# A change to a kernel

A Trainium2 kernel in raw Bass. Each change is traced through the code before it is run; then its result is given, and at the end why.

## The inputs

From the reference program:

~~~python
kernel_name = 'mk_decoder_preln_d2_seqx_r4_0a6ac5'
~~~

The reference program's inputs, by name, type and shape:

~~~text
x: float32 [8, 512, 256]
ctx_1024: float32 [8, 64, 256]
mask_BxSxS2_ff0: float32 [8, 512, 64]
L0_attn_w_attn: float32 [768, 256]
L0_attn_w_proj: float32 [256, 256]
L0_xattn_wq: float32 [256, 256]
L0_xattn_bq: float32 [256]
L0_xattn_wk: float32 [256, 256]
L0_xattn_bk: float32 [256]
L0_xattn_wv: float32 [256, 256]
L0_xattn_bv: float32 [256]
L0_xattn_wo: float32 [256, 256]
L0_xattn_bo: float32 [256]
L0_ffn_w_router: float32 [256]
L0_ffn_W_qkv: float32 [768, 256]
L0_ffn_W_out: float32 [256, 256]
L0_ffn_g1: float32 [256]
L0_ffn_g2: float32 [256]
L0_ffn_W1: float32 [682, 256]
L0_ffn_W2: float32 [682, 256]
L0_ffn_W3: float32 [256, 682]
L1_attn_qkv_w: float32 [768, 256]
L1_attn_proj_w: float32 [256, 256]
L1_attn_proj_b: float32 [256]
L1_attn_q_norm_w: float32 [16]
L1_attn_k_norm_w: float32 [16]
L1_xattn_WQ_w: float32 [256, 256]
L1_xattn_WQ_b: float32 [256]
L1_xattn_WK_w: float32 [256, 256]
L1_xattn_WK_b: float32 [256]
L1_xattn_WV_w: float32 [256, 256]
L1_xattn_WV_b: float32 [256]
L1_xattn_WO_w: float32 [256, 256]
L1_xattn_WO_b: float32 [256]
L1_ffn_w_up: float32 [8, 1024, 256]
L1_ffn_w_down: float32 [8, 256, 1024]
L1_ffn_b_up: float32 [8, 1024]
L1_ffn_b_down: float32 [8, 256]
L1_ffn_w_router: float32 [8, 256]
~~~

## The kernel

This version passes the check below. Parts that the changes do not touch are left out, as marked.

~~~python
from contextlib import ExitStack
import numpy as np
import concourse.bass as bass
from concourse import mybir
F32 = mybir.dt.float32
BF16 = mybir.dt.bfloat16
I32 = mybir.dt.int32
U32 = mybir.dt.uint32
ALU = mybir.AluOpType
ACT = mybir.ActivationFunctionType
AX = mybir.AxisListType.X
P = 128
B, S, D, H = 8, 512, 256, 16
HD = D // H
TT = S // P
KD = D // P
NG, GH = 4, 4
SPLITS = 6
ROWS = SPLITS * HD
# ... lines 20 to 33 left out
def make_constants(nc, c):
    made = nc.alloc_semaphore("constants_made")
    with nc.Block() as block:
        @block.gpsimd
        def _(pool):
# ... lines 39 to 50 left out
            view = c.head_ones[:].rearrange("p (h d) -> p h d", d=HD)
            pool.affine_select(out=view, in_=view, compare_op=ALU.is_ge, fill=0.0, base=0,
                               pattern=[[-HD, P // HD], [0, HD]], channel_multiplier=1).then_inc(made, 1)
            pool.wait_ge(made, 9)
            pool.affine_select(out=view, in_=view, compare_op=ALU.is_ge, fill=0.0, base=HD - 1,
                               pattern=[[HD, P // HD], [0, HD]], channel_multiplier=-1).then_inc(made, 1)
# ... lines 57 to 59 left out
def self_attention(nc, c, name, w_qk, w_v, w_o, causal, norm_weights=None, x_in=None, out_bias=None):
# ... lines 61 to 67 left out
    with ExitStack() as ctx:
        def sb(what, shape, dt=F32):
            return ctx.enter_context(nc.sbuf_tensor(f"{name}_{what}", shape, dt))
# ... lines 71 to 84 left out
        values = sb("values", [P, 2, TT, H, 32])
# ... lines 86 to 89 left out
        probs = sb("probs", [P, 8, S])
# ... lines 91 to 107 left out
        general = ps("general", [P, 2, S])
        max_ps = ps("max_ps", [P, 2, S])
        score_ps = ps("score_ps", [P, 3, S])
        out_ps = ps("out_ps", [P, S])
        ready, loaded, scaled = sem("ready"), sem("loaded"), sem("scaled")
# ... lines 113 to 166 left out
        def bank(*what):
            return place[what] % 2
# ... lines 169 to 174 left out
        with nc.Block() as block:
            @block.sync
            def _(sp):
# ... lines 178 to 197 left out
                def stack(b, g):
# ... lines 199 to 201 left out
                    rows = slice((g % 2) * 64, (g % 2) * 64 + 64)
                    for stk, item, which in ((q_stack, 2 * half, Q_PART), (k_stack, 2 * half + 1, K_PART)):
                        for r, part in enumerate(which):
                            sp.dma_start(stk[HD * r:HD * r + HD, GH * g:GH * g + GH, :],
                                         scratch[item, rows, part, :].rearrange("(h d) t -> d h t", d=HD)
# ... lines 207 to 234 left out
            def _(pool):
                pool.memset(values[:, :, :, :, HD:], 1.0).then_inc(ready, 1)
                pool.wait_ge(ready, 1)
                pool.memset(k_stack[SHIFT:KROWS], 1.0).then_inc(ready, 1)
                pool.wait_ge(ready, 2)
                if norm:
                    pool.memset(rms_eps[:], 1e-6).then_inc(ready, 1)
                if causal:
                    pool.memset(later[:, 0:S - P], 0.0).then_inc(ready, 1)
                    pool.tensor_copy(later[:, S - P:S], c.causal_qk[:]).then_inc(ready, 1)
                pool.wait_ge(loaded, 16 * LOADS)
                if norm:
                    pool.tensor_scalar(gains[:, 0:1], gains[:, 0:1], HD ** -0.5, None, ALU.mult).then_inc(scaled, 1)
                else:
                    pool.tensor_scalar(wqk[:, :, 0:D], wqk[:, :, 0:D], HD ** -0.5, None, ALU.mult).then_inc(scaled, 1)
# ... lines 250 to 324 left out
            def _(act):
                act.preload_act_table_set("natural_log_exp_and_others")
                act.wait_ge(ready, 4 if causal else 3)
# ... lines 328 to 339 left out
                def mean_square(b, i):
                    act.wait_ge(ss_full, 4 * b + i + 1)
                    wait(act, qk_normed, 4 * b + i - 1)
                    act.activation(log_ms[:, i % 2], general[:, bank("s", b, i)], ACT.Ln, bias=rms_eps[:], scale=1.0 / HD).then_inc(ss_log, 1)
# ... lines 344 to 360 left out
                def copy_out(n):
                    act.wait_ge(pv_done, 4 * n + 4)
                    wait(act, ot_full, n - 1)
                    act.activation(o_raw[:, n % 2], out_ps[:], ACT.Copy).then_inc(o_copied, 1)
# ... lines 365 to 368 left out
                def exponentials(n, i):
# ... lines 370 to 374 left out
                    act.activation(probs[:, i % 8, 0:w], score_ps[:, (16 * n + i) % 3, 0:w], ACT.Exp).then_inc(exp_done, 1)
# ... lines 376 to 461 left out
            def _(dve):
# ... lines 463 to 488 left out
                def valued(b, t):
                    dve.wait_ge(v_full, 2 * b + t + 1)
                    wait(dve, pv_done, 16 * (b - 1))
                    dve.tensor_copy(values[:, b % 2, 2 * t:2 * t + 2, :, 0:HD],
                                    general[:, bank("v", b, t)].rearrange("p (t h d) -> p t h d", t=2, d=HD)).then_inc(v_copied, 1)
# ... lines 494 to 506 left out
                def normalise(n):
# ... lines 508 to 511 left out
                    dve.reciprocal(r_sums[:], turned[:, :, :, HD]).then_inc(sums_inverted, 1)
                    dve.wait_ge(sums_inverted, n + 1)
                    wait(dve, ob_full, 2 * (b - 1) + g // 2 + 1)
                    dve.tensor_tensor(o_tok[:, :, 64 * g:64 * g + 64].rearrange("p t (h d) -> p t h d", d=HD), turned[:, :, :, 0:HD],
                                      r_sums[:].unsqueeze(3).to_broadcast([P, TT, GH, HD]), ALU.mult).then_inc(o_done, 1)
# ... lines 517 to 561 left out
                dve.wait_ge(ready, 4 if causal else 3)
# ... lines 563 to 594 left out
            def _(pe):
# ... lines 596 to 669 left out
                def with_values(n, j):
# ... lines 671 to 676 left out
                    for h in range(GH):
                        last = pe.matmul(out_ps[32 * h:32 * h + 32, S - w:S], values[:, b % 2, j, GH * g + h], probs[:, (4 * j + h) % 8, 0:w],
                                         start=(j == 0), stop=(j == TT - 1), tile_position=(0, 32 * h))
# ... lines 680 to 682 left out
                pe.wait_ge(ready, 4 if causal else 3)
# ... lines 684 to 693 left out
                    b, g = n // NG, n % NG
                    for j in range(TT):
                        for h in range(GH):
                            i = GH * j + h
                            score_tile(n, i)
                            if n + 2 < N:
                                max_tile(n + 2, i)
                            if h == 1 and (n, j) != (0, 0):
                                with_values(*((n, j - 1) if j else (n - 1, TT - 1)))
                        for use in chunk(b, g, j):
                            side_work(*use)
                with_values(N - 1, TT - 1)
                for use in closing:
                    side_work(*use)
    nc.clear_and_free_semaphores(made)
    nc.all_engine_barrier()
def cross_attention(nc, c, name, w_q, w_k, w_v, w_o, bias_q, bias_k, bias_v, bias_o, ctx_t, ctx_twice, mask=None):
    masked = mask is not None
    made = []
    S2 = ctx_t.shape[1] // B
    NP = H // 2
    SETS = NP // 2
    def sem(what):
        s = nc.alloc_semaphore(f"{name}_{what}")
        made.append(s)
        return s
    with ExitStack() as ctx:
        def sb(what, shape, dt=F32):
            return ctx.enter_context(nc.sbuf_tensor(f"{name}_{what}", shape, dt))
        def ps(what, shape, dt=F32):
            return ctx.enter_context(nc.psum_tensor(f"{name}_{what}", shape, dt))
        wq, wk, wv, wo = (sb(what, [P, KD, D]) for what in ("wq", "wk", "wv", "wo"))
        bias = sb("bias", [P, 4])
        bias_row, out_bias = sb("bias_row", [P, D]), sb("out_bias", [P, D])
        ctx_all = sb("ctx_all", [P, KD, S])
        ctx_one = sb("ctx_one", [P, 2, KD, P])
        k_all = sb("k_all", [P, KD, B * S2])
        k_blocks = sb("k_blocks", [P, 2, 2, 8, S2])
        stats = sb("stats", [P, TT, 6])
        mean_var = sb("mean_var", [P, TT, 2])
        var_eps = sb("var_eps", [P, TT])
        rstd = sb("rstd", [P, TT])
# ... lines 736 to 742 stand in the diff
        o_raw = sb("o_raw", [P, 2, 4, S])
        r_sums = sb("r_sums", [P, 2, H])
        o_norm = sb("o_norm", [P, TT, D])
        oT = sb("oT", [P, KD, S])
        if masked:
            mask_in = sb("mask_in", [P, 2, TT, S2])
            with_mask = sb("with_mask", [P, 2, 2, 4, S2])
        general = ps("general", [P, 2, S])
        max_ps = ps("max_ps", [P, 2, S])
        score_ps = ps("score_ps", [P, 2, S])
        out_ps = ps("out_ps", [P, 2, S])
        ready, scaled = sem("ready"), sem("scaled")
        k_loaded, q_loaded, rest_loaded = sem("k_loaded"), sem("q_loaded"), sem("rest_loaded")
        ctx_loaded = [sem(f"ctx_loaded{i}") for i in range(2)]
        ln_stats, ln_aggr, ln_eps, ln_rstd, ln_done = (sem(s) for s in ("ln_stats", "ln_aggr", "ln_eps", "ln_rstd", "ln_done"))
        xt_full, xt_copied, q_full, q_copied = (sem(s) for s in ("xt_full", "xt_copied", "q_full", "q_copied"))
        k_full, k_copied, k_blocked = sem("k_full"), sem("k_copied"), sem("k_blocked")
        v_full, v_half, v_copied = sem("v_full"), sem("v_half"), sem("v_copied")
        max_full, max_read, shifted = sem("max_full"), sem("max_read"), sem("shifted")
        score_full, exp_done = sem("score_full"), sem("exp_done")
        pv_full, o_copied, ot_full, sums_inverted, o_done = (sem(s) for s in ("pv_full", "o_copied", "ot_full", "sums_inverted", "o_done"))
        ob_full, ob_copied, e_full, x_biased, x_done = (sem(s) for s in ("ob_full", "ob_copied", "e_full", "x_biased", "x_done"))
        if masked:
            mask_loaded = [sem(f"mask_loaded{i}") for i in range(2)]
            mask_added = sem("mask_added")
        def quarter(b, s):
            work = []
            if s == 0:
                if b >= 2:
                    work += [("e", b - 2, 0), ("e", b - 2, 1)]
                if b + 2 < B:
                    work += [("xt", b + 2, 0), ("xt", b + 2, 1)]
            if s == 1:
                if b >= 1:
                    work += [("ot", b - 1, 0), ("ot", b - 1, 1)]
                if b + 2 < B:
                    work += [("q", b + 2, 0)]
            if s == 2:
                if b >= 1:
                    work += [("ot", b - 1, 2), ("ot", b - 1, 3)]
                if b + 2 < B:
                    work += [("q", b + 2, 1)]
# ... lines 785 to 797 left out
        def bank(*use):
            return place[use] % 2
# ... lines 800 to 802 left out
        with nc.Block() as block:
            @block.sync
            def _(sp):
                sp.dma_start(ctx_all[:], ctx_t.rearrange("(k p) n -> p k n", p=P)).then_inc(k_loaded, 16)
                sp.dma_start(wk[:], w_k.rearrange("(k p) n -> p k n", p=P)).then_inc(k_loaded, 16)
                sp.dma_start(bias[:, 0:2], bias_k).then_inc(k_loaded, 16)
                sp.dma_start(wq[:], w_q.rearrange("(k p) n -> p k n", p=P)).then_inc(q_loaded, 16)
                sp.dma_start(bias[:, 2:4], bias_q).then_inc(q_loaded, 16)
                for dst, src in ((wv, w_v), (wo, w_o)):
                    sp.dma_start(dst[:], src.rearrange("(k p) n -> p k n", p=P)).then_inc(rest_loaded, 16)
                sp.dma_start(bias_row[:], bias_v).then_inc(rest_loaded, 16)
                sp.dma_start(out_bias[:], bias_o).then_inc(rest_loaded, 16)
                for b in range(B):
                    wait(sp, v_full, b - 1)
                    sp.dma_start(ctx_one[:, b % 2], ctx_twice[b].rearrange("k p n -> p k n")).then_inc(ctx_loaded[b % 2], 16)
                    if masked:
                        wait(sp, shifted, 2 * (b - 1))
                        sp.dma_start(mask_in[:, b % 2], mask[b].rearrange("(t p) k -> p t k", p=P)).then_inc(mask_loaded[b % 2], 16)
            @block.gpsimd
            def _(pool):
                own_head = c.head_ones[:].rearrange("p (h d) -> p h d", d=HD)[:, :, 0:1].to_broadcast([P, 8, S2])
                def inverse_deviation(b):
                    pool.wait_ge(ln_aggr, TT * b + TT)
                    wait(pool, ln_done, TT * b)
                    pool.tensor_scalar(var_eps[:], mean_var[:, :, 1], 1e-5, None, ALU.add).then_inc(ln_eps, 1)
                    pool.wait_ge(ln_eps, b + 1)
                    pool.tensor_tensor(rstd[:], var_eps[:], c.minus_half[:, 0:TT], ALU.pow).then_inc(ln_rstd, 1)
                def spread_keys(b):
                    pool.wait_ge(k_copied, 2)
                    wait(pool, score_full, SETS * (b - 1))
                    for half in range(2):
                        keys = k_all[:, half, S2 * b:S2 * b + S2].unsqueeze(1).to_broadcast([P, 8, S2])
                        pool.tensor_tensor(k_blocks[:, b % 2, half], keys, own_head, ALU.mult).then_inc(k_blocked, 1)
                def shift(b, half):
                    pool.wait_ge(max_read, 4 * b + 2 * half + 2)
                    wait(pool, score_full, SETS * (b - 1) + 2 * half + 2 if b else 0)
                    least = neg_max[:, b % 2, :, 8 * half:8 * half + 8].unsqueeze(3).to_broadcast([P, TT, 8, S2])
                    if masked:
                        own = mask_in[:, b % 2].unsqueeze(2).to_broadcast([P, TT, 8, S2])
                        pool.tensor_tensor(shifts[:, half], least, own, ALU.add).then_inc(shifted, 1)
                    else:
                        pool.tensor_copy(shifts[:, half], least).then_inc(shifted, 1)
                def add_bias(b):
# ... lines 846 to 852 stand in the diff
                inverse_deviation(1)
                shift(0, 0)
                shift(0, 1)
                spread_keys(1)
                pool.wait_ge(rest_loaded, 16 * 4)
                add_bias(0)
                for b in range(B):
                    if b + 2 < B:
                        inverse_deviation(b + 2)
                    if b + 1 < B:
                        shift(b + 1, 0)
                        add_bias(b + 1)
                        shift(b + 1, 1)
                    if b + 2 < B:
                        spread_keys(b + 2)
            @block.scalar
            def _(act):
                act.preload_act_table_set("natural_log_exp_and_others")
                def transposed(b, k):
                    act.wait_ge(xt_full, 2 * b + k + 1)
                    wait(act, q_full, 2 * b)
                    act.activation(xnT[:, k], general[:, bank("xt", b, k)], ACT.Copy).then_inc(xt_copied, 1)
                def queries(b, i):
                    act.wait_ge(q_full, 2 * b + i + 1)
                    wait(act, score_full, SETS * (b - 2))
                    act.activation(q[:, b % 3, i], general[:, bank("q", b, i)], ACT.Identity, bias=bias[:, 2 + i:3 + i],
                                   scale=HD ** -0.5).then_inc(q_copied, 1)
                def exponentials(b, s):
                    act.wait_ge(score_full, SETS * b + s + 1)
                    wait(act, pv_full, 2 * (b - 1) + s // 2 + 1 if b else 0)
                    act.activation(probs[:, 2 * s:2 * s + 2], score_ps[:], ACT.Exp).then_inc(exp_done, 1)
                def copy_out(b, half):
                    act.wait_ge(pv_full, 2 * b + half + 1)
                    wait(act, ot_full, TT * (b - 1))
                    act.activation(o_raw[:, b % 2, 2 * half:2 * half + 2], out_ps[:], ACT.Copy).then_inc(o_copied, 1)
                def turned_back(b, k):
                    act.wait_ge(ob_full, 2 * b + k + 1)
                    wait(act, e_full, 2 * b)
                    act.activation(oT[:, k], general[:, bank("ob", b, k)], ACT.Copy).then_inc(ob_copied, 1)
                transposed(0, 0)
                transposed(0, 1)
                act.wait_ge(k_loaded, 16 * 3)
# ... lines 895 to 902 left out
                queries(1, 0)
                queries(1, 1)
                for b in range(B):
                    next2 = b + 2 < B
                    exponentials(b, 0)
                    if b >= 1:
                        copy_out(b - 1, 1)
                    if next2:
                        transposed(b + 2, 0)
                        transposed(b + 2, 1)
                    exponentials(b, 1)
                    if next2:
                        queries(b + 2, 0)
                    exponentials(b, 2)
                    copy_out(b, 0)
                    if next2:
                        queries(b + 2, 1)
                    exponentials(b, 3)
                    if b >= 1:
                        turned_back(b - 1, 0)
                        turned_back(b - 1, 1)
                copy_out(B - 1, 1)
                turned_back(B - 1, 0)
                turned_back(B - 1, 1)
            @block.vector
            def _(dve):
                def statistics(b):
                    wait(dve, ln_aggr, TT * b)
                    for t in range(TT):
                        dve.bn_stats(stats[:, t], c.x[:, b, t]).then_inc(ln_stats, 1)
                    wait(dve, ln_eps, b)
                    wait(dve, ln_done, TT * b)
                    for t in range(TT):
                        dve.wait_ge(ln_stats, TT * b + t + 1)
                        dve.bn_aggr(mean_var[:, t], stats[:, t]).then_inc(ln_aggr, 1)
                def layer_norm(b):
                    dve.wait_ge(ln_rstd, b + 1)
                    wait(dve, xt_full, 2 * b)
                    for t in range(TT):
                        dve.tensor_scalar(xn[:, t], c.x[:, b, t], mean_var[:, t, 0:1], rstd[:, t:t + 1],
                                          ALU.subtract, ALU.mult).then_inc(ln_done, 1)
                def valued(b):
                    dve.wait_ge(v_full, b + 1)
# ... lines 946 to 953 stand in the diff
                    dve.wait_ge(max_full, 4 * b + n + 1)
                    wait(dve, shifted, 2 * (b - 1))
                    least = neg_max[:, b % 2, 2 * pair:2 * pair + 2, 8 * half:8 * half + 8].rearrange("p t (r h) -> p r t h", r=2)
                    found = max_ps[:].rearrange("p r (t h k) -> p r t h k", t=2, k=S2)
                    if masked:
                        if n == 0:
                            dve.wait_ge(mask_loaded[b % 2], 16 * (b // 2) + 16)
                        wait(dve, max_read, 4 * b + n)
                        for r in range(2):
                            own = mask_in[:, b % 2, 2 * pair:2 * pair + 2].unsqueeze(2).to_broadcast([P, 2, 4, S2])
                            dve.tensor_tensor(with_mask[:, r], found[:, r], own, ALU.add).then_inc(mask_added, 1)
                        dve.wait_ge(mask_added, 2 * (4 * b + n) + 2)
                        found = with_mask[:]
                    dve.tensor_reduce(least, found, AX, ALU.max, negate=True).then_inc(max_read, 1)
                def normalise(b, t):
                    n = TT * b + t
                    dve.wait_ge(ot_full, n + 1)
                    wait(dve, o_done, n - 1)
                    heads = general[:, bank("ot", b, t)].rearrange("p (h d) -> p h d", d=32)
                    dve.reciprocal(r_sums[:, t % 2], heads[:, :, HD]).then_inc(sums_inverted, 1)
                    dve.wait_ge(sums_inverted, n + 1)
                    wait(dve, ob_full, 2 * b)
                    dve.tensor_tensor(o_norm[:, t].rearrange("p (h d) -> p h d", d=HD), heads[:, :, 0:HD],
                                      r_sums[:, t % 2].unsqueeze(2).to_broadcast([P, H, HD]), ALU.mult).then_inc(o_done, 1)
                def add(b, t):
                    dve.wait_ge(x_biased, b + 1)
                    dve.wait_ge(e_full, 2 * b + t + 1)
                    dst = c.x[:, b, 2 * t:2 * t + 2]
                    dve.tensor_tensor(dst, general[:, bank("e", b, t)].rearrange("p (t d) -> p t d", t=2), dst, ALU.add).then_inc(x_done, 1)
                statistics(0)
# ... lines 984 to 990 stand in the diff
                    maxima(0, n)
                for b in range(B):
                    more, next2 = b + 1 < B, b + 2 < B
                    if next2:
                        statistics(b + 2)
                        layer_norm(b + 2)
                    if more:
                        maxima(b + 1, 0)
                    if b >= 2:
                        add(b - 2, 0)
                        add(b - 2, 1)
                    if more:
                        maxima(b + 1, 1)
                    if b >= 1:
                        normalise(b - 1, 0)
                        normalise(b - 1, 1)
                    if more:
                        maxima(b + 1, 2)
                    if b >= 1:
                        normalise(b - 1, 2)
                        normalise(b - 1, 3)
                    if more:
                        maxima(b + 1, 3)
                        valued(b + 1)
                add(B - 2, 0)
                add(B - 2, 1)
                for t in range(TT):
                    normalise(B - 1, t)
                add(B - 1, 0)
                add(B - 1, 1)
                dve.wait_ge(x_done, 2 * B)
            @block.tensor
            def _(pe):
                def turn(b, k):
                    pe.wait_ge(ln_done, TT * b + TT)
                    for t in range(TT):
                        last = pe.transpose(general[:, bank("xt", b, k), P * t:P * t + P], xn[:, t, P * k:P * k + P], c.ident[:])
                    last.then_inc(xt_full, 1)
                def keys(b, i):
                    pe.wait_ge(k_loaded, 16 * 3)
                    for k in range(KD):
                        last = pe.matmul(general[:, bank("k", b, i)], wk[:, k, P * i:P * i + P], ctx_all[:, k], start=(k == 0), stop=(k == KD - 1))
# ... lines 1033 to 1061 left out
                                             start=(k == 0), stop=(k == KD - 1))
                    last.then_inc(e_full, 1)
                WORK = {"xt": turn, "k": keys, "q": queries, "v": value_rows, "ot": turn_out, "ob": turn_back, "e": output}
                def side_work(what, b, i):
                    m = place[what, b, i]
                    if m >= 2:
                        pe.wait_ge(*bank_read(*uses[m - 2]))
                    WORK[what](b, i)
                def maxima(b, n):
                    half, pair = n // 2, n % 2
                    if n == 0:
                        pe.wait_ge(k_blocked, 2 * b + 2)
                        pe.wait_ge(q_copied, 2 * b + 2)
                    if masked:
                        wait(pe, mask_added, 2 * (4 * b + n))
                    else:
                        wait(pe, max_read, 4 * b + n)
                    for t2 in range(2):
                        tok = slice(P * (2 * pair + t2), P * (2 * pair + t2) + P)
                        for r in range(2):
                            rows = slice(64 * r, 64 * r + 64)
                            last = pe.matmul(max_ps[:, r, 256 * t2:256 * t2 + 256], q[rows, b % 3, half, tok],
                                             k_blocks[rows, b % 2, half, 4 * r:4 * r + 4].rearrange("p h k -> p (h k)"),
                                             start=True, stop=True, tile_position=(64 * r, 0))
                    last.then_inc(max_full, 1)
                def scores(b, s):
                    half = s // 2
                    pe.wait_ge(shifted, 2 * b + half + 1)
                    wait(pe, exp_done, SETS * b + s)
                    for i in range(2):
                        p = 2 * s + i
                        for t in range(TT):
                            pe.matmul(score_ps[:, i, P * t:P * t + P], shifts[:, half, t, 2 * (p % 4):2 * (p % 4) + 2].rearrange("p h k -> p (h k)"),
                                      c.ident[:], is_transpose=True, start=(t == 0), stop=False, skip_group_check=True)
                    for i in range(2):
                        r = (2 * s + i) % 4
                        rows = slice(32 * r, 32 * r + 32)
                        last = pe.matmul(score_ps[:, i], k_blocks[rows, b % 2, half, 2 * r:2 * r + 2].rearrange("p h k -> p (h k)"),
                                         q[rows, b % 3, half], start=False, stop=True, tile_position=(32 * r, 0), skip_group_check=True)
                    last.then_inc(score_full, 1)
                def with_values(b, half):
                    pe.wait_ge(exp_done, SETS * b + 2 * half + 2)
# ... lines 1104 to 1113 stand in the diff
                    if use == ("v", 0, 0):
                        maxima(0, 0)
                        maxima(0, 1)
                maxima(0, 2)
                maxima(0, 3)
                for b in range(B):
                    for s in range(SETS):
                        scores(b, s)
                        if b + 1 < B:
                            maxima(b + 1, s)
                        if s == 0 and b >= 1:
                            with_values(b - 1, 1)
                        if s == 2:
                            with_values(b, 0)
                        for use in quarter(b, s):
                            side_work(*use)
                with_values(B - 1, 1)
                for use in closing:
                    side_work(*use)
    nc.clear_and_free_semaphores(made)
    nc.all_engine_barrier()
def mixture_of_depths(nc, c, w_router, w_qkv, w_o, gain1, gain2, w_1, w_2, w_3):
    made = []
    R = P
    SB = 2
    BS = B // SB
    F = w_1.shape[1]
    FT = -(-F // P)
    rows_of = lambda f: min(P, F - P * f)
    UNITS = BS * NG
    def sem(what):
        s = nc.alloc_semaphore(f"depths_{what}")
        made.append(s)
        return s
    with ExitStack() as ctx:
        def allocate(to):
            return (lambda what, shape, dt=F32: to.enter_context(nc.sbuf_tensor(f"depths_{what}", shape, dt)),
                    lambda what, shape, dt=F32: to.enter_context(nc.psum_tensor(f"depths_{what}", shape, dt)))
        sb, ps = allocate(ctx)
        wqkv = sb("wqkv", [P, KD, 3 * D])
        wo = sb("wo", [P, NG, D])
        gains = sb("gains", [P, 2, KD])
# ... lines 1156 to 1164 left out
        with ExitStack() as inner:
# ... lines 1166 to 1185 left out
            ready, router_loaded = sem("ready"), sem("router_loaded")
# ... lines 1187 to 1203 left out
            with nc.Block() as block:
# ... lines 1205 to 1216 left out
                def _(pool):
                    pool.iota(column[:], pattern=[[1, P]], base=0, channel_multiplier=0, allow_small_or_imprecise_dtypes=True).then_inc(ready, 1)
                    pool.memset(before[:], 1.0).then_inc(ready, 1)
                    pool.memset(counts[:], 0.0).then_inc(ready, 1)
                    pool.wait_ge(ready, 3)
                    pool.affine_select(out=before[:], in_=before[:], compare_op=ALU.is_gt, fill=0.0, base=0,
                                       pattern=[[-1, P]], channel_multiplier=1).then_inc(ready, 1)
# ... lines 1224 to 1234 left out
                    pool.tensor_scalar(wqkv[:, :, 0:D], wqkv[:, :, 0:D], HD ** -0.5, None, ALU.mult).then_inc(scaled, 1)
# ... lines 1236 to 1248 left out
                def _(dve):
# ... lines 1250 to 1294 left out
                    dve.wait_ge(ready, 4)
# ... lines 1296 to 1328 left out
        rows = sb("rows", [P, BS, D])
# ... lines 1330 to 1332 left out
        values = sb("values", [P, BS, H, 32])
        causal4 = sb("causal4", [P, GH, P], BF16)
        neg_max, sums, r_sums = (sb(what, [P, 4, GH]) for what in ("neg_max", "sums", "r_sums"))
        probs = sb("probs", [P, 3, GH, P])
# ... lines 1337 to 1342 left out
        general = ps("general", [P, 2, S])
        score_ps = ps("score_ps", [P, 2, S])
        turned_ps = ps("turned_ps", [P, 2, S])
        out_ps = ps("out_ps", [P, 2, S])
# ... lines 1347 to 1368 left out
        def bank(*use):
            return place[use][0]
        def nth(*use):
            return place[use][1]
        with nc.Block() as block:
            @block.sync
            def _(sp):
                for s in range(SB):
# ... lines 1377 to 1382 left out
                    for half in range(2):
                        for stk, item, which in ((q_stack, 2 * half, Q_PART), (k_stack, 2 * half + 1, K_PART)):
                            for r, part in enumerate(which):
                                sp.dma_start(stk[HD * r:HD * r + HD, 8 * half:8 * half + 8, :],
                                             scratch[item, :, part, :].rearrange("(h d) t -> d h t", d=HD)).then_inc(stacked, 16)
            @block.gpsimd
            def _(pool):
                def r_rms_of(which, first, count, step):
                    cut = slice(first, first + count)
# ... lines 1392 to 1395 left out
                pool.memset(values[:, :, :, HD:], 0.0).then_inc(constants, 1)
# ... lines 1397 to 1402 left out
                def attend(s):
                    for n in range(UNITS * s, UNITS * s + UNITS):
                        pool.wait_ge(sums_inverted, n + 1)
                        pool.tensor_tensor(probs[:, n % 3], probs[:, n % 3], r_sums[:, n % 4].unsqueeze(2).to_broadcast([P, GH, P]),
# ... lines 1407 to 1416 left out
            def _(act):
# ... lines 1418 to 1430 left out
                def copy_out(q):
                    act.wait_ge(pv_done, NG * q + NG)
                    wait(act, attn_full, q - 1)
                    act.activation(attended[:, q % 2], out_ps[:, q % 2], ACT.Copy).then_inc(attended_copied, 1)
                def attend(s):
                    for i in range(UNITS + 5):
                        n = UNITS * s + i
                        if i < UNITS:
                            act.wait_ge(max_done, n + 1)
                            wait(act, turned, n - 2)
                            for g in range(GH):
                                act.activation(probs[:, n % 3, g], score_ps[:, n % 2, P * g:P * g + P], ACT.Exp, bias=neg_max[:, n % 4, g:g + 1],
# ... lines 1443 to 1470 left out
            def _(dve):
                def normed(j, which, s):
                    dve.wait_ge(rms_done, (1, 1, 2, 3)[j])
                    wait(dve, t_full, 2 * j)
                    for i in range(BS):
                        q = BS * s + i
                        dve.tensor_scalar(rows[:, i], chosen[:, q], r_rms[:, which, q:q + 1], None, ALU.mult).then_inc(rows_done, 1)
# ... lines 1478 to 1483 left out
                def valued(s):
                    for i in range(2):
                        dve.wait_ge(v_full, 2 * s + i + 1)
                        wait(dve, pv_done, UNITS * s)
                        dve.tensor_copy(values[:, 2 * i:2 * i + 2, :, 0:HD],
                                        general[:, bank("v", s, i)].rearrange("p (t h d) -> p t h d", t=2, d=HD)
# ... lines 1490 to 1515 left out
                def feed_forward(s):
# ... lines 1517 to 1521 left out
                    for i in range(BS + 1):
                        if i < BS:
# ... lines 1524 to 1526 left out
                            dve.tensor_tensor(delta[:, q], out_ps[:, i % 2, 0:D], delta[:, q], ALU.add).then_inc(ff_added, 1)
# ... lines 1528 to 1548 left out
            def _(pe):
# ... lines 1550 to 1559 left out
                def turn(j):
                    pe.wait_ge(rows_done, BS * j + BS)
                    for k in range(KD):
                        free("xT", j, k)
                        for i in range(BS):
                            last = pe.transpose(general[:, bank("xT", j, k), P * i:P * i + P], rows[:, i, P * k:P * k + P], c.ident[:])
# ... lines 1566 to 1584 left out
                def scores(n):
# ... lines 1586 to 1591 left out
                    for h in range(GH):
                        cols = slice(P * q, P * q + P)
# ... lines 1594 to 1597 left out
                def turn_probs(n):
# ... lines 1599 to 1602 left out
                    for g in range(GH):
                        last = pe.transpose(turned_ps[:, n % 2, P * g:P * g + P], probs[:, n % 3, g], c.ident[:])
                    last.then_inc(turned, 1)
                def with_values(n):
# ... lines 1607 to 1613 left out
                    for h in range(GH):
                        last = pe.matmul(out_ps[32 * h:32 * h + 32, q % 2, P * g:P * g + P], values[:, q % BS, GH * g + h],
                                         probsT[:, n % 2, P * h:P * h + P], start=True, stop=True, tile_position=(0, 32 * h))
# ... lines 1617 to 1638 left out
                def feed_forward(s):
# ... lines 1640 to 1652 left out
                    for i in range(BS + 1):
                        if i < BS:
# ... lines 1655 to 1659 left out
                            for f in range(FT):
                                last = pe.matmul(out_ps[:, i % 2, 0:D], gated[0:rows_of(f), f, P * i:P * i + P], w3[0:rows_of(f), f],
# ... lines 1662 to 1682 left out
def mixture_of_experts(nc, c, w_router, w_up, b_up, w_down, b_down, out):
# ... lines 1684 to 1695 left out
    with ExitStack() as ctx:
        def sb(what, shape, dt=F32):
            return ctx.enter_context(nc.sbuf_tensor(f"experts_{what}", shape, dt))
# ... lines 1699 to 1721 left out
        earlier = sb("earlier", [P, P])
# ... lines 1723 to 1744 left out
        rows = nc.dram_tensor("expert_rows_dram", [B * S, D], F32).ap()
# ... lines 1746 to 1756 left out
        ready, ln_stats, ln_aggr, ln_eps, ln_rstd, ln_done = (
            sem(s) for s in ("ready", "ln_stats", "ln_aggr", "ln_eps", "ln_rstd", "ln_done"))
# ... lines 1759 to 1782 left out
        with nc.Block() as block:
            @block.sync
            def _(sp):
# ... lines 1786 to 1788 left out
                for b in range(B):
                    sp.wait_ge(ln_done, TT * b + TT)
                    sp.dma_start(rows[S * b:S * b + S].rearrange("(t p) d -> p t d", p=P), xn[:, b % 2]).then_inc(rows_stored[b % 2], 16)
# ... lines 1792 to 1802 left out
            def _(pool):
                for e in range(E):
                    pool.memset(count[:, :, e], float(e)).then_inc(ready, 1)
                pool.memset(ones[:], 1.0).then_inc(ready, 1)
                pool.memset(earlier[:], 1.0).then_inc(ready, 1)
                pool.memset(tile0[:], 0.0).then_inc(ready, 1)
                pool.memset(expert[:], 0.0).then_inc(ready, 1)
                pool.iota(thresholds[:], pattern=[[0, E], [P, NT]], base=0, channel_multiplier=0, allow_small_or_imprecise_dtypes=True).then_inc(ready, 1)
                pool.iota(tile_number[:], pattern=[[1, TABLE]], base=0, channel_multiplier=0, allow_small_or_imprecise_dtypes=True).then_inc(ready, 1)
                pool.iota(numbers[:], pattern=[[P, NT]], base=1, channel_multiplier=1, allow_small_or_imprecise_dtypes=True).then_inc(ready, 1)
                pool.iota(row_number[:], pattern=[[1, P]], base=0, channel_multiplier=0, allow_small_or_imprecise_dtypes=True).then_inc(ready, 1)
                pool.wait_ge(ready, E + 8)
                pool.affine_select(out=earlier[:], in_=earlier[:], compare_op=ALU.is_gt, fill=0.0, base=0,
                                   pattern=[[1, P]], channel_multiplier=-1).then_inc(ready, 1)
                for b in range(B):
                    pool.wait_ge(ln_aggr, TT * b + TT)
                    n = slice(TT * b, TT * b + TT)
# ... lines 1820 to 1829 left out
                def gather(i, slot):
                    hold(pool, located, i + 1, pool_passed)
                    hold(pool, turned, i - 1, pool_passed)
                    pool.indirect_dma_start(out=tile_rows[:, slot], out_offset=None, in_=rows,
# ... lines 1834 to 1883 left out
            def _(dve):
# ... lines 1885 to 1916 left out
                dve.wait_ge(ready, E + 9)
# ... lines 1918 to 1974 left out
                def take(i, slot):
                    hold(dve, weighted, i - 1, dve_passed)
                    hold(dve, added, 16 * (i - 1), dve_passed)
                    column = slice(i, i + 1) if isinstance(i, int) else bass.ds(i, 1)
# ... lines 1979 to 2054 left out
                        for k in range(KD):
                            last = pe.matmul(up_ps[:, 2 * slot + u // 4, P * (u % 4):P * (u % 4) + P], up_now[:, slot, k, P * u:P * u + P],
                                             tileT[:, slot, k], start=(k == 0), stop=(k == KD - 1))
                        if u % 4 == 3:
                            last.then_inc(up_full, 1)
                def output(i, slot):
                    e = expert_at(pe, i)
                    pe.wait_ge(gelu_done, UT * i + UT)
                    wait(pe, weighted, i - 1)
                    for u in range(UT):
                        last = pe.matmul(down_ps[:, slot, 0:D], hidden[:, slot, u], down[:, bass.ds(e, 1), D * u:D * u + D].rearrange("p o d -> p (o d)"),
                                         start=(u == 0), stop=(u == UT - 1))
                    last.then_inc(down_full, 1)
                turn(0, 0)
                turn(1, 1)
                units(0, 0)
                def tile(i, slot):
                    units(i + 1, 1 - slot)
                    turn(i + 2, slot)
                    output(i, slot)
                tile_loop(pe, tile)
                units(TILES - 1, 0)
                output(TILES - 2, 1)
                output(TILES - 1, 0)
    nc.clear_and_free_semaphores(made)
    nc.all_engine_barrier()
class Shared:
    def __init__(self, nc, ctx):
        def sb(name, shape, dt=F32):
            return ctx.enter_context(nc.sbuf_tensor(name, shape, dt))
        self.x = sb("x_stream", [P, B, TT, D])
        self.ident = sb("ident", [P, P])
        self.ident_b = sb("ident_b", [P, P], BF16)
        self.causal_kq = sb("causal_kq", [P, P], BF16)
        self.causal_qk = sb("causal_qk", [P, P], BF16)
        self.head_ones = sb("head_ones", [P, P])
        self.minus_half = sb("minus_half", [P, 32])
def lay_out(**a):
    a = {k: np.asarray(v) for k, v in a.items()}
    def out_rows(w, bias=None):
        rows = np.zeros((NG, GH, 32, D), np.float32)
        rows[:, :, :HD] = w.reshape(NG, GH, HD, D)
        if bias is not None:
# ... lines 2098 to 2104 stand in the diff
                name + "_bv": np.tile(bv, (P, 1))}
    S2 = a["ctx_1024"].shape[1]
    t = lambda w: np.ascontiguousarray(w.T)
    qkv0, qkv1 = t(a["L0_attn_w_attn"]), t(a["L1_attn_qkv_w"])
    return {
        "x": a["x"],
        "l0_qk": np.ascontiguousarray(qkv0[:, :2 * D]), "l0_v": np.ascontiguousarray(qkv0[:, 2 * D:]),
        "l0_o": t(a["L0_attn_w_proj"]),
        "l1_qk": np.ascontiguousarray(qkv1[:, :2 * D]), "l1_v": np.ascontiguousarray(qkv1[:, 2 * D:]),
        "l1_o": t(a["L1_attn_proj_w"]), "l1_ob": np.tile(a["L1_attn_proj_b"], (P, 1)),
        "ctx_t": np.ascontiguousarray(a["ctx_1024"].reshape(B * S2, D).T),
        "ctx_twice": np.ascontiguousarray(np.repeat(a["ctx_1024"].transpose(0, 2, 1).reshape(B, KD, P, 1, S2), 2, axis=3)).reshape(B, KD, P, P),
        "mask": a["mask_BxSxS2_ff0"],
        **cross("x0", a["L0_xattn_wq"], a["L0_xattn_wk"], a["L0_xattn_wv"], a["L0_xattn_wo"],
                a["L0_xattn_bq"], a["L0_xattn_bk"], a["L0_xattn_bv"], a["L0_xattn_bo"]),
        **cross("x1", t(a["L1_xattn_WQ_w"]), t(a["L1_xattn_WK_w"]), t(a["L1_xattn_WV_w"]), t(a["L1_xattn_WO_w"]),
                a["L1_xattn_WQ_b"], a["L1_xattn_WK_b"], a["L1_xattn_WV_b"], a["L1_xattn_WO_b"]),
        "mod_router": np.tile(a["L0_ffn_w_router"], (P, 1)), "mod_qkv": t(a["L0_ffn_W_qkv"]), "mod_o": out_rows(t(a["L0_ffn_W_out"])),
        "mod_g1": np.ascontiguousarray(a["L0_ffn_g1"].reshape(KD, P).T), "mod_g2": np.ascontiguousarray(a["L0_ffn_g2"].reshape(KD, P).T),
        "mod_w1": t(a["L0_ffn_W1"]), "mod_w2": t(a["L0_ffn_W2"]), "mod_w3": t(a["L0_ffn_W3"]),
        "moe_router": t(a["L1_ffn_w_router"]), "moe_up": np.ascontiguousarray(a["L1_ffn_w_up"].transpose(0, 2, 1)),
        "moe_down": np.ascontiguousarray(a["L1_ffn_w_down"].transpose(0, 2, 1)), "moe_bu": np.ascontiguousarray(a["L1_ffn_b_up"].reshape(8, -1, P).transpose(2, 0, 1)), "moe_bd": np.tile(a["L1_ffn_b_down"].reshape(1, 8, D), (P, 1, 1)),
        "l1_qg": np.tile(a["L1_attn_q_norm_w"], P // HD).reshape(P, 1),
        "l1_kg": np.tile(a["L1_attn_k_norm_w"], P // HD).reshape(P, 1),
    }
def cross_stage(nc, c, name, i, masked):
    w = lambda what: i[f"{name}_{what}"]
    cross_attention(nc, c, "cross" + name, w("wq"), w("wk"), w("wv"), w("wo"), w("bq"), w("bk"), w("bv"), w("bo"),
                    i["ctx_t"], i["ctx_twice"], i["mask"] if masked else None)
STAGES = {
    "1": lambda nc, c, i: self_attention(nc, c, "self0", i["l0_qk"], i["l0_v"], i["l0_o"], True, x_in=i["x"]),
    "2": lambda nc, c, i: cross_stage(nc, c, "x0", i, False),
    "3": lambda nc, c, i: mixture_of_depths(nc, c, *(i["mod_" + w] for w in ("router", "qkv", "o", "g1", "g2", "w1", "w2", "w3"))),
    "4": lambda nc, c, i: self_attention(nc, c, "self1", i["l1_qk"], i["l1_v"], i["l1_o"], False, norm_weights=(i["l1_qg"], i["l1_kg"]), out_bias=i["l1_ob"]),
    "5": lambda nc, c, i: cross_stage(nc, c, "x1", i, True),
    "6": lambda nc, c, i: mixture_of_experts(nc, c, i["moe_router"], i["moe_up"], i["moe_bu"], i["moe_down"], i["moe_bd"], i["out"]),
}
def program(nc, i):
    with ExitStack() as ctx:
        c = Shared(nc, ctx)
        constants_made = make_constants(nc, c)
        nc.clear_and_free_semaphores(constants_made)
        nc.all_engine_barrier()
        for stage in STAGES.values():
            stage(nc, c, i)
def kernel(**inputs):
# ... lines 2151 to 2161 left out
    return np.array(r.results[0]["out_dram"]).reshape(B, S, D)
~~~

## The check

Each version is built for the chip and then run in the instruction-level simulator with its race detector on. The run must end, and the outputs must be finite and agree with the reference within bounds. A version can fail by a data race, a semaphore race, a deadlock, NaN or inf, wrong values, a read of memory that it has not written, or a refusal by the build. The simulator fills memory that was never written with NaN and refuses most reads of bytes that still belong to an earlier tile. The race detector takes semaphore waits and drains, with what follows from them, as order. Queue order serves between TensorE's matmuls and transposes, except in the row-tile case below; on another engine it does not order a compute instruction's write after an earlier compute instruction's read, whatever the distance. It also counts as data races, when nothing orders them, two engines on one PSUM bank and 32-partition quadrant, reads included; two matmuls from different row tiles of one tiling mode into one bank and quadrant; and two Pool instructions in which different Q7 cores both read or both write the same 16 partitions, the cores being counted from each operand's start partition. A wait on an engine's compute instruction covers its earlier compute instructions. Most reads of SBUF or PSUM bytes last written under another tensor's name are refused, padding included.

## Change 1, to the kernel above

~~~diff
--- before.py
+++ after.py
@@ -736,7 +736,7 @@
         xn = sb("xn", [P, TT, D])
         xnT = sb("xnT", [P, KD, S])
         q = sb("q", [P, 3, 2, S])
-        values = sb("values", [P, 2, NP, 32])
+        values = sb("values", [P, 2, NP, 2, 32])
         neg_max = sb("neg_max", [P, 2, TT, H])
         shifts = sb("shifts", [P, 2, TT, 8, S2])
         probs = sb("probs", [P, NP, S])
@@ -846,7 +846,12 @@
                     pool.wait_ge(ln_done, TT * b + TT)
                     pool.tensor_tensor(c.x[:, b], c.x[:, b], out_bias[:].unsqueeze(1).to_broadcast([P, TT, D]), ALU.add).then_inc(x_biased, 1)
                 inverse_deviation(0)
-                pool.memset(values[:], 1.0).then_inc(ready, 1)
+                pool.memset(values[:], 0.0).then_inc(ready, 1)
+                pool.wait_ge(ready, 1)
+                for slot in range(2):
+                    for r in range(2):
+                        pool.memset(values[S2 * r:S2 * r + S2, slot, :, r, HD:], 1.0).then_inc(ready, 1)
+                pool.wait_ge(ready, 5)
                 pool.wait_ge(q_loaded, 32)
                 pool.tensor_scalar(bias[:, 2:4], bias[:, 2:4], HD ** -0.5, None, ALU.mult).then_inc(scaled, 1)
                 spread_keys(0)
@@ -946,8 +951,8 @@
                     wait(dve, pv_full, 2 * (b - 1))
                     for r in range(2):
                         rows = slice(S2 * r, S2 * r + S2)
-                        heads = lambda a: a.rearrange("p (s r c d) -> p s r c d", s=2, r=2, d=HD)[:, :, r]
-                        dve.tensor_tensor(values[rows, b % 2, :, 0:HD].rearrange("p (s c) d -> p s c d", s=2), heads(general[rows, bank("v", b, 0), 0:D]),
+                        heads = lambda a: a.rearrange("p (h r d) -> p h r d", r=2, d=HD)[:, :, r]
+                        dve.tensor_tensor(values[rows, b % 2, :, r, 0:HD], heads(general[rows, bank("v", b, 0), 0:D]),
                                           heads(bias_row[rows]), ALU.add).then_inc(v_half if r == 0 else v_copied, 1)
                 def maxima(b, n):
                     half, pair = n // 2, n % 2
@@ -984,7 +989,7 @@
                 layer_norm(0)
                 statistics(1)
                 layer_norm(1)
-                dve.wait_ge(ready, 1)
+                dve.wait_ge(ready, 5)
                 dve.wait_ge(rest_loaded, 16 * 4)
                 valued(0)
                 for n in range(4):
@@ -1104,10 +1109,8 @@
                     pe.wait_ge(v_copied, b + 1)
                     wait(pe, o_copied, 2 * b + half)
                     for i in range(4):
-                        for r in range(2):
-                            rows = slice(S2 * r, S2 * r + S2)
-                            last = pe.matmul(out_ps[32 * i:32 * i + 32, r], values[rows, b % 2, 4 * half + i], probs[rows, 4 * half + i],
-                                             start=True, stop=True, tile_position=(S2 * r, 32 * i))
+                        last = pe.matmul(out_ps[64 * (i % 2):64 * (i % 2) + 64, i // 2], values[:, b % 2, 4 * half + i].rearrange("p r d -> p (r d)"),
+                                         probs[:, 4 * half + i], start=True, stop=True, tile_position=(0, 64 * (i % 2)))
                     last.then_inc(pv_full, 1)
                 for use in opening:
                     side_work(*use)
@@ -2098,7 +2101,7 @@
             rows[0, 0, HD] = bias
         return rows.reshape(NG, P, D)
     def cross(name, wq, wk, wv, wo, bq, bk, bv, bo):
-        paired = np.arange(D).reshape(2, 2, 4, HD).transpose(0, 2, 1, 3).reshape(D)
+        paired = np.arange(D)
         return {name + "_wq": np.ascontiguousarray(wq[:, paired]), name + "_wk": np.ascontiguousarray(wk[:, paired]), name + "_wv": wv,
                 name + "_wo": wo, name + "_bo": np.tile(bo, (P, 1)),
                 name + "_bq": np.ascontiguousarray(bq[paired].reshape(KD, P).T), name + "_bk": np.ascontiguousarray(bk[paired].reshape(KD, P).T),
~~~

### Trace

1. The hunks, in order.
- Hunk 1: `values` in `cross_attention` grows from `[P, 2, NP, 32]` to `[P, 2, NP, 2, 32]`.
- Hunk 2: Pool memsets all of `values` to 0.0, waits `ready >= 1`, does four memsets of 1.0 into `values[S2*r:S2*r+S2, slot, :, r, HD:]`, then waits `ready >= 5`.
- Hunk 3: `valued` writes `values[rows, b % 2, :, r, 0:HD]`; the head split becomes `(h r d)`.
- Hunk 4: the DVE wait on `ready` goes from 1 to 5.
- Hunk 5: `with_values` issues four matmuls with K = 128, M = 64, instead of eight with K = 64, M = 32, into `out_ps[64*(i%2):+64, i//2]`.
- Hunk 6: `paired` becomes the identity for `wq`, `wk`, `bq`, `bk`.

2. Shapes. `ctx_twice` is reshaped from `(B, KD, P, 2, S2)` to `(B, KD, P, P)`, so S2 = 64; `ctx_all` of `[P, KD, S]` with B*S2 = 512 agrees. NP = 8, SETS = 4, HD = 16. `values` goes from 2*8*32*4 = 2 KiB to 4 KiB per partition, a small growth, and lines 736 to 742 show no other change.

3. The `ready` count. One increment from the zero memset and 2*2 from the ones make 5. The waits are at 1 (Pool), 5 (Pool) and 5 (DVE). Could `ready >= 1` be met by another increment? The four later memsets stand behind `pool.wait_ge(ready, 1)`, so only the zero memset can meet it. The value 5 needs all five. Lines 895 to 902 and 1033 to 1061 are left out; no printed line holds another wait on `ready` in this stage.

4. Zero memset against the ones. Both write `values[..., HD:]`; `pool.wait_ge(ready, 1)` orders the second after the first.

5. The four ones-memsets among themselves, with no wait between them. Their order is (slot 0, r 0), (slot 0, r 1), (slot 1, r 0), (slot 1, r 1), on partitions 0-63, 64-127, 0-63, 64-127. The check counts two Pool instructions in which different Q7 cores write the same 16 partitions, the cores counted from each operand's start. Start 0 gives cores 0-3 for partitions 0-63, and start 64 gives cores 0-3 for partitions 64-127. The first and third memsets share partitions 0-63 with the same start, so the same core serves each 16-block; the second and fourth share 64-127, also with the same start. An r 0 and an r 1 memset share no partition. Their bytes are disjoint as well, since slot or r differs. No conflict among these four.

6. Those memsets against Pool neighbours. The Trainium skill, GPSIMD Engine Reference, warns that consecutive Pool instructions are no barrier between cores. An r 1 memset writes partitions 64-127 as cores 0-3, while a full-height instruction writes them as cores 4-7, so any unordered full-height Pool write would conflict. Before them: `inverse_deviation(0)` ends with the `rstd` write, then the zero memset; `pool.wait_ge(ready, 1)` waits on the memset and, by the check's rule, covers the earlier `rstd` and `var_eps` writes. After them: `tensor_scalar(bias[:, 2:4], ...)` and `spread_keys(0)` stand behind `pool.wait_ge(ready, 5)`. Both sides are closed by printed waits. Start partitions 0 and 64 are quadrant starts, the memory is SBUF, and the pattern is `[64, 8, 16]` with step 64 elements.

7. `valued`. The output `values[rows, slot, :, r, 0:HD]` is `[64, 8, 16]`. `heads` splits 256 columns as h = 8, r = 2, d = 16 and picks r, giving `[64, 8, 16]` with head 2h + r. Pair 0 gets heads 0 and 1, pair 3 heads 6 and 7, pair 7 heads 14 and 15. One input is in PSUM, one in SBUF, all on `rows`. `valued(0)` follows `dve.wait_ge(ready, 5)`. For b = 2, slot 0 is rewritten after `pv_full >= 2`, both halves of batch 0; for b = 7, after `pv_full >= 12`, which covers batch 5.

8. Heads in the scores. With the identity, `q[:, slot, half]` row 16j + d is head 8*half + j. `scores` uses p = 2s + i, `r = p % 4`, rows 32r to 32r + 31 and blocks 2r, 2r + 1, so pair p holds heads 8*(p//4) + 2*(p%4) + {0, 1} = 2p + {0, 1}, on partitions 0-63 and 64-127 of `probs[:, p]`. For p = 5: half 1, r 1, heads 10 and 11, which step 7 also gives. The maxima and shifts index the same row positions, and `bq`, `bk` follow the same permutation.

9. The matmul. The stationary operand `values[:, slot, p]` is `[128, 64]`. Partitions 0-63 hold [v of head 2p, ones, zeros]; partitions 64-127 hold [zeros, v of head 2p+1, ones]. The off-diagonal blocks keep the 0.0 of the first memset, because neither the ones nor `valued` touch them, so every byte read has been written under the name `values`. Output rows 0-31 are head 2p with its sum at row 16, rows 32-63 head 2p+1. TensorE reaches the memsets through `v_copied >= b + 1`, which follows the DVE wait on `ready` and covers the r 0 add.

10. PSUM placement. i = 0: partitions 0-63, bank 0; i = 1: 64-127, bank 0; i = 2 and 3: the same in bank 1. Each write is 512 fp32, one bank. The Trainium skill, PSUM — Partial Sum Buffer, states that a first matmul clears bits only in its bank and written quadrants; each matmul here has `start=True, stop=True` on its own quadrants. All four are row tile 0, and the column position equals the output's start partition. All 128 partitions of both banks are written before `copy_out` reads at `pv_full >= 2b + half + 1`. The unchanged `o_copied >= 2b + half` holds the overwrite, and `last` carries the increment, matmuls completing in program order.

11. Does the output order match `wo`, which is unpermuted? `o_raw` index j = 2*half + bank, quadrant c. Old: bank r, quadrant i, and `valued` split columns as (s r c), head 8s + 4r + c, so head = 4j + c. New: p = 4*half + i, bank i//2, quadrant 2*(i%2) + r, head 2p + r = 8*half + 4*(i//2) + 2*(i%2) + r = 4j + c. Half 0, i 1, r 0: head 2, j 0, c 2. Half 1, i 3, r 1: head 15, j 3, c 3. The layout in `o_raw` is identical, so `turn_out`, which is left out, and `normalise` receive the same arrangement.

12. Removed waits. The old inner loop held none. The reads of `probs` still follow `exp_done >= 4b + 2*half + 2`, covering pairs 4*half to 4*half + 3, and `pv_full` still rises once per call.

13. Weighing. No fault was found in counts, head order or PSUM placement. The riskiest new access is the memset starting at partition 64, whose core numbering differs from the full-height Pool instructions around it; `pool.wait_ge(ready, 1)` closes it before and `pool.wait_ge(ready, 5)` after. The version is expected to pass.

Verdict before the run: it passes the check (chance of passing: 88 in 100).

### Result

The version passed the check. It also gave the right result on a Trainium2 chip.

## Why change 1 passed

A near version failed with a data race:

~~~text
RaceCondition: Serialization hazard (Pool instruction with Q7 core 0 writing SBUF partitions 64-79 then Pool instruction with Q7 core 4 writing SBUF partitions 64-79): the earlier instruction is Pool instruction #205 and engine Pool is only synchronized with Pool instructions through #201 when the current instruction issues; two Q7 cores both reading, or both writing, the same 16 SBUF partitions at the same time can corrupt data and hang the Pool engine (seen on trn2 hardware). Make the Pool engine wait for the earlier instruction's completion before it issues the current one.
Earlier instruction:
[cut]
~~~

From that version to this one:

~~~diff
--- before.py
+++ after.py
@@ -852,4 +852,5 @@
                     for r in range(2):
                         pool.memset(values[S2 * r:S2 * r + S2, slot, :, r, HD:], 1.0).then_inc(ready, 1)
+                pool.wait_ge(ready, 5)
                 pool.wait_ge(q_loaded, 32)
                 pool.tensor_scalar(bias[:, 2:4], bias[:, 2:4], HD ** -0.5, None, ALU.mult).then_inc(scaled, 1)
~~~

The weakest place is the memset `values[S2 * r:S2 * r + S2, slot, :, r, HD:]` with r = 1, which starts at partition 64 (S2 = 64). The check counts Q7 cores from each operand's start partition. Core 0 therefore writes partitions 64-79 there, while a full-height Pool instruction writes them as core 4 (64 / 16). Two such writes need a wait between them, although their bytes differ.

`pool.wait_ge(ready, 1)` closes the side before, and `pool.wait_ge(ready, 5)` (1 + 2 × 2 increments) the side after.

The near version lacks the second wait. Its `pool.wait_ge(q_loaded, 32)` orders only DMAs. The message reports core 0, then core 4, on partitions 64-79, with Pool synchronized only through #201. The earlier instruction #205 lies four past #201, so it is likely the last ones-memset (slot 1, r 1), with #201 the zero memset. The later one is likely `pool.tensor_scalar(bias[:, 2:4], ...)`.

The rule comes from the check and the message. The Trainium skill, GPSIMD Engine Reference, agrees that consecutive Pool instructions are no barrier between cores. No chip run of the near version is shown; the passing version was right on a chip.

The trace in hindsight. Step 6 decided it: it named the memset starting at partition 64, numbered as cores 0-3 against 4-7 for full-height Pool writes, and closed it with `pool.wait_ge(ready, 1)` and `pool.wait_ge(ready, 5)`. The near version's message shows that exact conflict. Steps 3 and 11 rested partly on left-out lines: other waits on `ready`, and `turn_out`. Step 9's order from the memsets to TensorE rested on printed lines, `dve.wait_ge(ready, 5)` and the `v_copied` wait. The pass and the right result on the chip settle the head order and the `o_raw` layout for these inputs.

To carry over. When a raw Bass change adds a Pool instruction whose operand starts at a partition other than 0, list the Pool instructions before and after it that write (or, for an input, read) the same partitions from another start, and check that a Pool wait on the earlier one's increment or on that of a later Pool compute instruction, or a Pool drain, stands between them, even where the bytes are disjoint.
